# A change to a kernel

A Trainium2 kernel in raw Bass for eight cores. Each change is traced through the code before it is run; then its result is given, and at the end why.

## The inputs

From the reference program:

~~~python
kernel_name = 'mk_xattn_seq_d2_seqx_r2_32ed6f'
~~~

The reference program's inputs, by name, type and shape, before any split over the cores:

~~~text
x: float32 [16, 256, 512]
ctx_1024: float32 [16, 256, 512]
mask_Bx1x1xS2_if1: int32 [16, 1, 1, 256]
mask_Bx1xSxS2_if1: int32 [16, 1, 256, 256]
L0_xattn_wq: float32 [512, 1024]
L0_xattn_wk: float32 [512, 1024]
L0_xattn_wv: float32 [512, 1024]
L0_xattn_wo: float32 [1024, 512]
L0_xattn_norm_w: float32 [512]
L1_xattn_sa_wq: float32 [512, 512]
L1_xattn_sa_bq: float32 [512]
L1_xattn_sa_wk: float32 [512, 512]
L1_xattn_sa_bk: float32 [512]
L1_xattn_sa_wv: float32 [512, 512]
L1_xattn_sa_bv: float32 [512]
L1_xattn_sa_wo: float32 [512, 512]
L1_xattn_sa_bo: float32 [512]
L1_xattn_ca_wq: float32 [512, 512]
L1_xattn_ca_bq: float32 [512]
L1_xattn_ca_wk: float32 [512, 512]
L1_xattn_ca_bk: float32 [512]
L1_xattn_ca_wv: float32 [512, 512]
L1_xattn_ca_bv: float32 [512]
L1_xattn_ca_wo: float32 [512, 512]
L1_xattn_ca_bo: float32 [512]
L1_xattn_ffn_w1: float32 [2048, 512]
L1_xattn_ffn_b1: float32 [2048]
L1_xattn_ffn_w2: float32 [512, 2048]
L1_xattn_ffn_b2: float32 [512]
L1_xattn_ln1_g: float32 [512]
L1_xattn_ln1_b: float32 [512]
L1_xattn_ln2_g: float32 [512]
L1_xattn_ln2_b: float32 [512]
L1_xattn_ln3_g: float32 [512]
L1_xattn_ln3_b: float32 [512]
~~~

## The kernel

This version passes the check below. Parts that the changes do not touch are left out, as marked.

~~~python
from contextlib import ExitStack
import concourse.bass as bass
from concourse import mybir
ALU = mybir.AluOpType
ACT = mybir.ActivationFunctionType
AX = mybir.AxisListType
F32 = mybir.dt.float32
F32R = mybir.dt.float32r
I32 = mybir.dt.int32
P = 128
D = 512
S = 256
H = 16
B = 2
CORES = 8
KC = D // P
TB = S // P
UF = 256
CU = UF // P
PIECE = KC * UF
LO = PIECE
F = 2048
NG = F // UF
RMS_EPS = 1e-6
LN_EPS = 1e-5
MASKED = -1e30
RSQRT_SEED = float(0x5F3759DF)
RSQRT_STEPS = 3
RSQRT_OPS = 2 + 4 * RSQRT_STEPS
L0, SA, CA, FFN = range(4)
HEAD = {L0: 64, SA: 32, CA: 32}
HU = {n: UF // d for n, d in HEAD.items()}
ITEMS = ([(L0, 0, 0), (L0, 0, 1), (L0, 1, 0), (L0, 1, 1), (L0, 2, 0), (L0, 3, 0), (L0, 2, 1), (L0, 3, 1)]
         + [(layer, u, b) for layer in (SA, CA) for b in range(B) for u in range(H * 32 // UF)])
NI = len(ITEMS)
G0 = [sum(HU[ITEMS[m][0]] for m in range(i)) for i in range(NI + 1)]
NH = G0[NI]
UNIT = [{L0: 0, SA: 4, CA: 6}[layer] + u for layer, u, _ in ITEMS]
KINDS = ("q", "k", "v", "wo")
def last_item(layer, b):
    return max(i for i in range(NI) if ITEMS[i][0] == layer and ITEMS[i][2] == b)
def first_of_unit(i):
    return i == UNIT.index(UNIT[i])
def item_of(g):
    return max(i for i in range(NI) if G0[i] <= g)
W_NAMES = [(kind, n) for n in range(8) for kind in KINDS] + [(f, g) for g in range(NG) for f in ("w1", "w2")]
NEARLY = 6
EARLY = 2
NSPLIT = 4
FILL = 6
FIRST_LOADS = "p0 p1 p2 p3 cols p4 x0 p5 p6 p7 x1"
PLAN = """
# ... lines 53 to 166 left out
LAYER_NAME = {"sa": SA, "ca": CA, "ffn": FFN}
HEAD_STAGES = {"s": "scores", "e": "exp", "t": "tr", "a": "att", "f": "fill"}
def entry(token):
    name, _, part = token.lstrip("+*").partition(".")
    half = name[-1] if name[-1] in "ab" else ""
    name = name[:len(name) - len(half)]
    kind = name.rstrip("0123456789")
    n = name[len(kind):]
    if token[0] in "+*":
        return ("piece", (kind + n, int(part)) if part else (kind, int(n)))
    if half:
        return ("job", (kind, int(n)), "ab".index(half))
    if kind in HEAD_STAGES:
        return (HEAD_STAGES[kind], int(n))
    if kind == "wo":
        return ("job", ("wo", int(n), int(part)), None)
    if kind == "nv":
        return ("job", ("nv", int(n)), None)
    if kind in LAYER_NAME:
        return ("job", ("xT", LAYER_NAME[kind], int(n), int(part)), None)
    if kind == "ln":
        return ("ln", part, int(n))
    if kind == "res":
        return ("res", LAYER_NAME[part[:-1]], int(part[-1]))
    if kind == "m":
        return ("merge", int(n), int(part))
    if kind == "zero":
        return ("zero", int(n), int(part))
    if kind == "mask":
        return ("mask", LAYER_NAME[part[:-1]], int(part[-1]))
    return (kind, int(n))
SCHEDULE = [entry(token) for token in PLAN.split()]
JOBS = []
# ... lines 200 to 202 left out
JOB = {name: n for n, name in enumerate(JOBS)}
JOB_HI = {}
for _n, _name in enumerate(JOBS):
    JOB_HI[_name] = sum(x[0] not in ("wo", "nv") for x in JOBS[:_n + 1])
PIECES = [e[1] for e in SCHEDULE if e[0] == "piece"]
NPC = len(PIECES)
NSTAGE = 3
WARM_UP = 40
DVE_LO = {entry(token)[1] for token in PLAN.split() if token[0] == "*"}
LN_LAST = 5
LAST_OPS = 4
SPLIT = set(PIECES[:NSPLIT])
def hi_count(p, half):
    return sum(2 if x in SPLIT else 1 for x in PIECES[:p]) + (half + 1 if PIECES[p] in SPLIT else 1)
def lo_count(name, half=1):
    mine = [x for x in PIECES if (x in DVE_LO) == (name in DVE_LO)]
    return sum(2 if x in SPLIT else 1 for x in mine[:mine.index(name)]) + (half + 1 if name in SPLIT else 1)
def pack_row_groups(layer):
    return P // HEAD[layer]
def pack_count(i, r):
    per = {L0: 0, SA: 3, CA: 3}
    return sum(per[ITEMS[m][0]] for m in range(i + 1) if r < pack_row_groups(ITEMS[m][0]))
PARTS = ((0, 0), (0, 1), (1, 0))
def matmul3(pe, out, lhs, rhs, first, last):
    for n, (a, b) in enumerate(PARTS):
        mm = pe.matmul(out, lhs[a], rhs[b], start=first and n == 0, stop=last and n == 2)
    return mm
def rsqrt_ops(eng, v, r, t, chain):
    chain(eng.tensor_scalar(r.bitcast(I32), v.bitcast(I32), -0.5, RSQRT_SEED, ALU.mult, ALU.add))
    chain(eng.tensor_scalar(v, v, -0.5, None, ALU.mult))
    for _ in range(RSQRT_STEPS):
        chain(eng.tensor_tensor(t, r, r, ALU.mult))
        chain(eng.tensor_tensor(t, t, v, ALU.mult))
        chain(eng.tensor_scalar(t, t, 1.5, None, ALU.add))
        chain(eng.tensor_tensor(r, r, t, ALU.mult))
def chain_on(eng, s, base):
    done = [0]
    def chain(ins):
        done[0] += 1
        ins.then_inc(s, 1)
        eng.wait_ge(s, base + done[0])
    return chain
def wait_from(eng, s, n):
    if n > 0:
        eng.wait_ge(s, n)
COL_NW = 0
COL_BIAS = {(layer, kind): KC + (3 * n + m) * KC for n, layer in enumerate((SA, CA)) for m, kind in enumerate("qkv")}
COL_B1 = KC + 6 * KC
NCOL = COL_B1 + F // P
def decoder(nc, x, acts, w, cols, rows, mask_k, mask_qk, out):
    with ExitStack() as ctx:
        def sb(name, shape, dt=F32):
            return ctx.enter_context(nc.sbuf_tensor(name, shape, dt))
        def ps(name):
            return ctx.enter_context(nc.psum_tensor(name, [P, 512], F32))
        def sem(name):
            return ctx.enter_context(nc.semaphore(name))
        ring = sb("ring", [P, 2, 4, 2 * PIECE], F32R)
        S_W = 2 * PIECE
        V_AT = 4 * S_W
        V_W = {layer: HU[layer] * P for layer in HEAD}
        region = sb("region", [P, V_AT + TB * V_W[SA]], F32R)
# ... lines 265 to 267 left out
        pT = [sb(f"pT_{n}", [P, 2, TB, S], F32R) for n in ("hi", "lo")]
        oT = [sb(f"oT_{n}", [P, CU, S], F32R) for n in ("hi", "lo")]
        probs = sb("probs", [P, 3, TB, S])
        X = [sb(f"x{b}", [P, TB, D]) for b in range(B)]
# ... lines 272 to 284 left out
        rstd = sb("rstd", [P, B, TB])
        rtmp = sb("rtmp", [P, B, TB])
        stats = sb("stats", [P, TB, 6])
        mv = sb("mv", [P, TB, 2])
        ve = sb("ve", [P, TB])
        root = sb("root", [P, TB + 1])
        shift = sb("shift", [P, 1])
        rs = sb("rs", [P, TB])
        ntmp = sb("ntmp", [P, TB])
        early = pack[:, 0, 0:2 * PIECE].rearrange("p (n m c t) -> p n m c t", n=2, m=EARLY, c=CU)
        def hidden_parts(m):
            return [early[:, part, m] if m < EARLY else pT[part][:, m % 2] for part in range(2)]
        def hidden_raw(m):
            return mask_raw[:, :, :].bitcast(F32) if m < EARLY else probs[:, m % 2, :, :]
        scores_ps = [ps("scores0"), ps("scores1")]
        probsT_ps = [ps("probsT0"), ps("probsT1")]
        out_ps = [ps("out0"), ps("out1")]
        job_ps = [ps("job0"), ps("job1")]
        y_ps = [scores_ps, probsT_ps]
# ... lines 304 to 315 left out
        s_job = sem("s_job")
# ... lines 317 to 329 left out
        s_merged = sem("s_merged")
# ... lines 331 to 337 left out
        s_y = sem("s_y")
        s_yadd = sem("s_yadd")
        s_bn = sem("s_bn")
        s_stats = sem("s_stats")
        s_ln = sem("s_ln")
        s_rs = sem("s_rs")
        s_center = sem("s_center")
        s_normed = sem("s_normed")
        s_last = sem("s_last")
        s_sqrt = sem("s_sqrt")
        s_last_gain = sem("s_last_gain")
        s_last_shift = sem("s_last_shift")
        s_fin = sem("s_fin")
        stages = [(stage[:, n, :], s_w[n]) for n in range(NSTAGE)] + [
            (rows_sb[:, :, :, :].rearrange("p n r f -> p (n r f)")[:, n * PIECE:(n + 1) * PIECE], s_early[n])
            for n in range(NEARLY - NSTAGE)]
        def stage_of(p):
            if p < NEARLY:
                return *stages[p], 16
            return *stages[p % NSTAGE], 16 * ((p - NEARLY) // NSTAGE + 2)
        def S_view(n):
            return [region[:, n * S_W + part * LO:n * S_W + part * LO + PIECE].rearrange("p (c t) -> p c t", c=KC)
                    for part in range(2)]
        def source(kind, i):
            layer, _, b = ITEMS[i]
            if layer == L0:
                return 2 * b + (kind != "q")
            return 1 if layer == CA and kind != "q" else 0
        def v_windows(i):
            layer = ITEMS[i][0]
            size = TB * V_W[layer]
            if layer == L0:
                at = V_AT + i % 2 * size
            else:
                at = V_AT if i % 2 else 2 * S_W
            return region[:, at:at + size].rearrange("p (t w) -> p t w", t=TB)
        def v_columns(part, i, side=None):
            flat = v_windows(i).rearrange("p t (c w) -> p (t c) w", c=CU)
            if HEAD[ITEMS[i][0]] == 64:
                cols = flat.rearrange("p g (x e) -> p g x e", e=64)
                return cols[:, :, 0:4:3] if part == 0 else cols[:, :, 1:3]
            cols = flat.rearrange("p g (x e) -> p g x e", e=32)
            if part == 0:
                return cols[:, :, 0:16:5]
            return cols[:, :, 2:8:5] if side == 0 else cols[:, :, 8:14:5]
        def ring_slot(kind, n):
            return ring[:, n % 2, KINDS.index(kind), :]
# ... lines 385 to 389 left out
        FFN_ORDER = [(f, g) for g in range(NG) for f in ("w1", "w2")]
        def piece_dest(name):
            kind, n = name
            if kind in ("xT", "cT", "cT2"):
                at = 2 * n if kind == "xT" else 2 * n + 1 if kind == "cT" else 1
                flat = region[:, at * S_W:(at + 1) * S_W]
            elif kind in KINDS:
                flat = ring_slot(kind, n)
            else:
                flat = ffn_places[FFN_ORDER.index(name)]
            return [flat[:, part * LO:part * LO + PIECE] for part in range(2)]
        def wide(flat, name):
            return flat.rearrange("p (c f) -> p c f", c=CU if name[0] in ("wo", "w2") else KC)
        def weights(name):
            return [wide(x, name) for x in piece_dest(name)]
        def qk_view(i):
            if ITEMS[i][0] == L0:
                return pack[:, i % 2, 0:4 * CU * S].rearrange("p (n c t) -> p n c t", n=4, c=CU)
            return nat
        def pack_view(i):
            return pack[:, i % 2, :].rearrange("p (n h t) -> p n h t", n=2, h=8)
        def wait_packed(eng, i):
            for r in range(pack_row_groups(ITEMS[i][0])):
                eng.wait_ge(s_pack[r], 16 * pack_count(i, r))
# ... lines 414 to 445 left out
        def wait_weights(eng, name, half=1):
            eng.wait_ge(s_wlo_dve if name in DVE_LO else s_wlo_pool, lo_count(name, half))
        def ln_batch(k):
            return k % 2
        block = ctx.enter_context(nc.Block())
        @block.sync
        def _(sp):
            def load_piece(p):
                if p >= NEARLY:
                    before = p - NSTAGE if p >= NEARLY + NSTAGE else p - NEARLY
                    wait_weights(sp, PIECES[before])
                kind, n = PIECES[p]
                if kind in ("xT", "cT", "cT2"):
                    src = acts[n, 0 if kind == "xT" else 1]
                else:
                    src = w[W_NAMES.index((kind, n))]
                place, loaded, _ = stage_of(p)
                sp.dma_start(place, src).then_inc(loaded, 16)
            def load_mask(layer, b):
                if layer == SA:
                    sp.dma_start(mask_raw[:, :, :], mask_qk[b, 0].rearrange("(t p) k -> p t k", p=P)).then_inc(s_m, 16)
                else:
                    sp.dma_start(mask_raw[:, 0, :], mask_k[b, 0, 0].partition_broadcast(P)).then_inc(s_m, 16)
            def load_rows(n):
                sp.dma_start(rows_sb[:, n % 2, :, :], rows[n].partition_broadcast(P)).then_inc(s_rows[n % 2], 16)
# ... lines 471 to 482 left out
            for e in SCHEDULE:
# ... lines 484 to 487 left out
                elif e == ("scores", G0[4]):
                    for name in PIECES[NSTAGE:NEARLY]:
                        wait_weights(sp, name)
                    load_rows(0)
                    load_rows(1)
                    sp.wait_ge(s_sumsq, B)
                    load_mask(*masks.pop(0))
                elif e[0] == "mask" and masks:
                    sp.wait_ge(s_mask, 4 - len(masks))
                    load_mask(*masks.pop(0))
                elif e[0] == "job" and e[2] == 1 and e[1][0] in "qk":
# ... lines 499 to 505 left out
                    if layer == L0 or not both:
                        continue
                    sp.wait_ge(s_job_done, JOB[e[1]] + 1)
                    wait_from(sp, s_scores, G0[i - 1] if i >= 2 else 0)
                    for r in range(pack_row_groups(layer)):
                        src = nat[r * d:(r + 1) * d, :, :, :]
# ... lines 512 to 514 left out
                        for a, b in moves:
                            sp.dma_start(a.bitcast(F32), b.bitcast(F32)).then_inc(s_pack[r], 16)
                elif e[:2] == ("ln", "stats") and e[2] == 2:
                    sp.wait_ge(s_fin, 2 * TB)
                    load_rows(2)
                elif e[:2] == ("ln", "scale") and e[2] >= 4:
                    b = ln_batch(e[2])
                    for t in range(TB):
                        if e[2] < LN_LAST:
                            sp.wait_ge(s_fin, TB * e[2] + t + 1)
                        elif t == 0:
                            sp.wait_ge(s_last_shift, 1)
                        else:
                            sp.wait_ge(s_fin, TB * e[2] + 1)
                        sp.dma_start(out_v[b, :, t], X[b][:, t, :]).then_inc(s_store, 16)
            sp.wait_ge(s_store, 16 * B * TB)
        @block.tensor
        def _(pe):
            def transposes(bank, tiles):
                for n, tile in enumerate(tiles):
                    tr = pe.transpose(bank[:, n * P:(n + 1) * P], tile, ident[:, :])
                return tr
            def job(name, half):
# ... lines 538 to 587 left out
                elif kind == "xT":
# ... lines 589 to 591 left out
                    else:
                        pe.wait_ge(s_fin, TB * (2 * (layer - CA) + b + 1))
                    mm = transposes(bank, [X[b][:, t, c * P:(c + 1) * P] for c in (2 * n2, 2 * n2 + 1)
                                           for t in range(TB)])
                else:
# ... lines 597 to 609 left out
                    if half == 0:
                        return
                mm.then_inc(s_job, 1)
            def ffn_tile(n, t):
                b, g = divmod(n, NG)
                wt = weights(("w2", g))
                for c in range(CU):
                    mm = matmul3(pe, y_ps[b][t][:, :], [s[:, c, t * P:(t + 1) * P] for s in hidden_parts(n)],
                                 [s[:, c, :] for s in wt], g == 0 and c == 0, g == NG - 1 and c == CU - 1)
                mm.then_inc(s_y, 1)
            def ffn_out(n):
                b, g = divmod(n, NG)
                pe.wait_ge(s_job_done, JOB[("h", n)] + 1)
                if b == 0:
                    wait_weights(pe, ("w2", g))
                if g == 0:
                    if b == 0:
                        pe.wait_ge(s_exp, NH)
                    else:
                        pe.wait_ge(s_pT_lo, NH)
                if n == 2 * NG - 2:
                    ffn_tile(n, 0)
                elif n == 2 * NG - 1:
                    ffn_tile(n, 0)
                    for m in (n - 1, n):
                        ffn_tile(m, 1)
                else:
                    for t in range(TB):
                        ffn_tile(n, t)
            def scores_of_two(g, i, c):
                if c == 0:
                    pe.wait_ge(s_job_done, max(JOB[("q", i)], JOB[("k", i)]) + 1)
                wait_from(pe, s_exp, g)
                qk = qk_view(i)
                for t in range(TB):
                    for n, (a, b) in enumerate(PARTS):
                        for r in range(2):
# ... lines 647 to 649 left out
                            if t == TB - 1 and n == 2:
                                mm.then_inc(s_scores, 1)
            def scores(g):
                i = item_of(g)
# ... lines 654 to 666 left out
                for t in range(TB):
                    into = bank[:, t * S:(t + 1) * S]
                    mm = pe.matmul(into, pk[0:96, 0, slot, t * P:(t + 1) * P], pk[0:96, 1, slot, :],
                                   start=True, stop=True)
                mm.then_inc(s_scores, 1)
            def transpose_probs(g):
                pe.wait_ge(s_exp, g + 1)
                wait_from(pe, s_pT_lo, g - 1)
                transposes(probsT_ps[g % 2], [probs[:, g % 3, t, kb * P:(kb + 1) * P] for kb in range(TB)
                                              for t in range(TB)]).then_inc(s_probsT, 1)
# ... lines 677 to 694 left out
            def fill(n):
                for _ in range(FILL):
                    if n % 2:
                        pe.matmul(out_ps[1][:, 0:P], ident[:, :].bitcast(F32R), ident[:, :].bitcast(F32R),
                                  start=True, stop=True)
                    else:
                        transposes(out_ps[1], [ident[:, :]])
# ... lines 702 to 716 left out
        def xT_dest(name):
            _, layer, b, n = name
            return [s[:, 2 * n:2 * n + 2, :] for s in S_view(3 * b if layer == FFN else 0)]
        def two(bank):
            return bank[:, :].rearrange("p (c t) -> p c t", c=2)
        def v_bank(bank, i):
            return bank[:, :].rearrange("p (g x e) -> p g x e", g=TB * CU, e=HEAD[ITEMS[i][0]])
        def both_sides(c):
            for side in range(2):
                here, there = slice(64 * side, 64 * side + 64), slice(64 - 64 * side, 128 - 64 * side)
                yield here, out_ps[c][here, side * S:(side + 1) * S], out_ps[c][there, side * S:(side + 1) * S]
        def bias_col(layer, kind, i, c):
            at = COL_BIAS[(layer, kind)] + ITEMS[i][1] * CU + c
            return cols_sb[:, at:at + 1]
        @block.scalar
        def _(act):
# ... lines 733 to 751 left out
            def job(name):
                kind = name[0]
                if kind in ("wo", "nv"):
                    return
                n = JOB[name]
                bank = job_ps[n % 2]
                act.wait_ge(s_job, n + 1)
                if kind in ("q", "k"):
                    i = name[1]
                    layer = ITEMS[i][0]
                    if layer == L0:
                        wait_from(act, s_scores, G0[i - 1] if i >= 2 else 0)
                    elif ITEMS[i - 1][0] != L0:
                        wait_packed(act, i - 1)
                    hi = qk_view(i)[:, 0 if kind == "q" else 2, :, :]
                    if layer == L0:
                        ins = act.activation(hi, two(bank), ACT.Copy)
                    else:
                        for c in range(CU):
                            ins = act.activation(hi[:, c, :], bank[:, c * S:(c + 1) * S], ACT.Identity,
                                                 bias=bias_col(layer, kind, i, c))
                elif kind == "v":
                    i = name[1]
                    wait_from(act, s_pv, G0[i - 1] if i >= 2 else 0)
                    if ITEMS[i][0] != L0:
                        act.wait_ge(s_zero, 2 if i % 2 == 0 else 4)
                    ins = act.activation(v_columns(0, i), v_bank(bank, i), ACT.Copy)
                elif kind == "xT":
                    ins = act.activation(xT_dest(name)[0], two(bank), ACT.Copy)
                else:
                    m = name[1]
                    g = m % NG
                    if m < EARLY:
                        act.wait_ge(s_scores, G0[NI - 1])
                        act.wait_ge(s_mask, 2 * B)
                        if m:
                            act.wait_ge(s_job_done, JOB[("h", m - 1)] + 1)
                    elif m < EARLY + 2:
                        act.wait_ge(s_probsT, NH - 1 + m % 2)
                        act.wait_ge(s_pv, NH - 1 + m % 2)
                    else:
                        act.wait_ge(s_y, 2 * (m - 1))
                        act.wait_ge(s_job_done, JOB[("h", m - 2)] + 1)
                    for c in range(CU):
                        b1 = cols_sb[:, COL_B1 + g * CU + c:COL_B1 + g * CU + c + 1]
                        act.activation(hidden_raw(m)[:, c, :], bank[:, c * S:(c + 1) * S], ACT.Relu, bias=b1)
                        ins = act.activation(hidden_parts(m)[0][:, c, :], bank[:, c * S:(c + 1) * S], ACT.Relu, bias=b1)
                ins.then_inc(s_job_hi, 1)
# ... lines 800 to 812 left out
            def probsT_hi(g):
                act.wait_ge(s_probsT, g + 1)
                wait_from(act, s_pv, g - 1)
                act.activation(pT[0][:, g % 2, :, :], two(probsT_ps[g % 2]), ACT.Copy).then_inc(s_pT_hi, 1)
            def take_low(i, c):
                act.wait_ge(s_pv, (G0[i] * (1 - c) + G0[i + 1] * (1 + c)) // 2)
                wait_from(act, s_merged, CU * (i - 1) + c + 1 if i else 0)
                for here, _, low in both_sides(c):
                    ins = act.activation(o_low[here, c, :], low, ACT.Copy)
                ins.then_inc(s_low, 1)
            def unit_output(i):
                layer = ITEMS[i][0]
                act.wait_ge(s_job_done, JOB[("nv", i)] + 1)
                if i:
                    act.wait_ge(s_job, JOB[("wo", i - 1, TB - 1)] + 1)
                if layer == L0:
                    ins = act.activation(oT[0][:, :, :], o_sum[:, i % 2, :, :], ACT.Copy)
                else:
                    for c in range(CU):
                        ins = act.activation(oT[0][:, c, :], o_sum[:, i % 2, c, :], ACT.Identity,
                                             bias=bias_col(layer, "v", i, c))
                ins.then_inc(s_o_hi, 1)
            def last_roots(k):
                act.activation(root[:, TB:TB + 1], ident[:, 0:1], ACT.Sqrt)
                for t in range(TB):
                    act.wait_ge(s_last, t * (LAST_OPS + 1) + 1)
                    act.activation(root[:, t:t + 1], ve[:, t:t + 1], ACT.Sqrt, scale=-2.0).then_inc(s_sqrt, 1)
                    if t == 0:
                        act.wait_ge(s_last, LAST_OPS + 1)
                        y = X[ln_batch(k)][:, 0, :]
                        act.activation(y, y, ACT.Identity, bias=shift[:, 0:1], scale=rs[:, 0:1]).then_inc(s_normed, 1)
            p = 0
            for e in SCHEDULE:
                if e[0] == "piece":
                    piece_hi(p)
                    p += 1
                elif e[0] == "job" and e[2] != 0:
# ... lines 850 to 860 left out
        def piece_lo(eng, p, done):
# ... lines 862 to 876 left out
            else:
                if name in SPLIT:
                    first = slice(0, PIECE // 2)
                    eng.tensor_tensor(lo[:, first], raw[:, first], hi[:, first], ALU.subtract).then_inc(done, 1)
                    eng.wait_ge(s_whi, hi_count(p, 1))
                rest = slice(PIECE // 2 if name in SPLIT else 0, PIECE)
                ins = eng.tensor_tensor(lo[:, rest], raw[:, rest], hi[:, rest], ALU.subtract)
            ins.then_inc(done, 1)
        LN_OPS = 1 + RSQRT_OPS
        def ln_row(k, n):
            return rows_sb[:, (k // 2) % 2, n, :]
        def wait_rows(eng, layer):
            n = layer - SA
            eng.wait_ge(s_rows[n % 2], 16 * (n // 2 + 1))
        @block.gpsimd
        def _(pool):
            pool.memset(ident[:, :], 0.0).then_inc(s_ident, 1)
            pool.wait_ge(s_ident, 1)
            pool.affine_select(out=ident[:, :].bitcast(F32R), in_=ident[:, :], compare_op=ALU.not_equal, fill=1.0,
                               base=0, pattern=[[-1, P]], channel_multiplier=1).then_inc(s_ident, 1)
            def inverse_rms(b):
                pool.wait_ge(s_sumsq, b + 1)
                rsqrt_ops(pool, sumsq[:, b, :], rstd[:, b, :], rtmp[:, b, :], chain_on(pool, s_rms, b * RSQRT_OPS))
            def residual(layer, b):
                wait_rows(pool, layer)
                pool.wait_ge(s_job, JOB[("xT", layer, b, 1)] + 1)
                row = rows_sb[:, (layer - SA) % 2, 0, :].unsqueeze(1).to_broadcast([P, TB, D])
                pool.tensor_tensor(X[b][:, :, :], X[b][:, :, :], row, ALU.add).then_inc(s_res, 1)
            def spread_inverse(i):
                layer = ITEMS[i][0]
                pool.wait_ge(s_inv, i + 1)
                if i:
                    pool.wait_ge(s_job, JOB[("nv", i - 1)] + 1)
                pool.tensor_copy(inv_rep[:, :].rearrange("p (t h e) -> p t h e", t=TB, e=HEAD[layer]),
                                 inv_sum[:, i % 2, :, 0:HU[layer]].unsqueeze(3).to_broadcast([P, TB, HU[layer], HEAD[layer]])
                                 ).then_inc(s_inv_rep, 1)
            def zero(buf, t):
                if buf == 0:
                    pool.wait_ge(s_job, JOB[("v", 7)] + 1)
                    pool.wait_ge(s_job, JOB[("q", 7)] + 1)
                else:
                    pool.wait_ge(s_pv, G0[8])
                pool.memset(v_windows(8 + buf)[:, t, :].bitcast(F32), 0.0).then_inc(s_zero, 1)
            def ln_rsqrt(k):
                chain = chain_on(pool, s_ln, k * LN_OPS)
                pool.wait_ge(s_stats, k + 1)
                wait_from(pool, s_fin, TB * k)
                chain(pool.tensor_scalar(ve[:, :], mv[:, :, 1], LN_EPS, None, ALU.add))
                rsqrt_ops(pool, ve[:, :], rs[:, :], ntmp[:, :], chain)
                pool.sem_inc(s_rs, 1)
            def finish_first_tile(k):
                y = X[ln_batch(k)][:, 0, :]
                wait_rows(pool, SA + k // 2)
                pool.wait_ge(s_normed, 1)
                pool.tensor_tensor(y, y, ln_row(k, 1), ALU.mult).then_inc(s_last_gain, 1)
                pool.wait_ge(s_last_gain, 1)
                pool.tensor_tensor(y, y, ln_row(k, 2), ALU.add).then_inc(s_last_shift, 1)
            p = 0
            for e in SCHEDULE:
                if e[0] == "piece":
                    if e[1] not in DVE_LO:
                        piece_lo(pool, p, s_wlo_pool)
                    p += 1
                elif e[0] == "rms":
                    inverse_rms(e[1])
                elif e[0] == "rep":
                    spread_inverse(e[1])
                elif e[0] == "res":
                    residual(e[1], e[2])
                elif e[0] == "zero":
                    zero(e[1], e[2])
                elif e[0] == "ln" and e[1] == "rsqrt":
                    if e[2] == LN_LAST:
                        finish_first_tile(e[2])
                    else:
                        ln_rsqrt(e[2])
        @block.vector
        def _(dve):
            def job(name):
                kind = name[0]
                n = JOB[name]
                bank = job_ps[n % 2]
                if kind == "wo":
                    _, i, t = name
                    layer, u, b = ITEMS[i]
                    y = X[b][:, t, :]
                    if layer == L0:
                        dve.wait_ge(s_x[b], 16)
                    elif t == 0:
                        dve.wait_ge(s_res, 2 * (layer - SA) + b + 1)
                    dve.wait_ge(s_job, n + 1)
                    dve.wait_ge(s_job_done, n)
                    dve.tensor_tensor(y, y, bank[:, :], ALU.add).then_inc(s_job_done, 1)
                    return
                if kind == "nv":
                    i = name[1]
                    dve.wait_ge(s_merged, CU * (i + 1))
                    dve.wait_ge(s_job, n + 1)
                    dve.wait_ge(s_job_done, n)
                    dve.tensor_tensor(o_sum[:, i % 2, :, :], two(bank), o_sum[:, i % 2, :, :], ALU.mult).then_inc(s_job_done, 1)
                    return
                dve.wait_ge(s_job_hi, JOB_HI[name])
                if kind in ("q", "k"):
                    i = name[1]
                    layer = ITEMS[i][0]
                    at = 0 if kind == "q" else 2
                    hi, lo = qk_view(i)[:, at, :, :], qk_view(i)[:, at + 1, :, :]
                    if layer == L0:
                        ins = dve.tensor_tensor(lo, two(bank), hi, ALU.subtract)
                    else:
                        for c in range(CU):
                            ins = dve.scalar_tensor_tensor(out=lo[:, c, :], in0=bank[:, c * S:(c + 1) * S],
                                                           scalar=bias_col(layer, kind, i, c), in1=hi[:, c, :],
                                                           op0=ALU.add, op1=ALU.subtract)
                elif kind == "v":
                    i = name[1]
                    if ITEMS[i][0] == L0:
                        ins = dve.tensor_tensor(v_columns(1, i), v_bank(bank, i), v_columns(0, i), ALU.subtract)
                    else:
                        for side in range(2):
                            heads = slice(2 * side, 2 * side + 2)
                            ins = dve.tensor_tensor(v_columns(1, i, side), v_bank(bank, i)[:, :, heads],
                                                    v_columns(0, i)[:, :, heads], ALU.subtract)
                elif kind == "xT":
                    hi, lo = xT_dest(name)
                    ins = dve.tensor_tensor(lo, two(bank), hi, ALU.subtract)
                else:
                    hi, lo = hidden_parts(name[1])
                    ins = dve.tensor_tensor(lo, hidden_raw(name[1]), hi, ALU.subtract)
                ins.then_inc(s_job_done, 1)
            def sum_squares(b):
                dve.wait_ge(s_x[b], 16)
                wait_from(dve, s_sumsq, b)
                for t, unused in enumerate((mask_add[:, :, :], mask_raw[:, :, :].bitcast(F32))):
                    squares = unused.rearrange("p t s -> p (t s)")
                    ins = dve.tensor_tensor_reduce(out=squares, in0=X[b][:, t, :], in1=X[b][:, t, :], scale=1.0 / D,
                                                   scalar=RMS_EPS, op0=ALU.mult, op1=ALU.add,
                                                   accum_out=sumsq[:, b, t:t + 1])
                ins.then_inc(s_sumsq, 1)
            def convert_mask(layer, b):
                n = 2 * (layer - SA) + b
                dve.wait_ge(s_m, 16 * (n + 1))
                wait_from(dve, s_max, G0[8 + 2 * n])
                mt = TB if layer == SA else 1
                dve.tensor_scalar(mask_add[:, 0:mt, :], mask_raw[:, 0:mt, :], 0.0, MASKED, ALU.is_equal,
                                  ALU.mult).then_inc(s_mask, 1)
                dve.wait_ge(s_mask, n + 1)
            def maxima(g):
# ... lines 1025 to 1027 left out
                if layer == L0:
                    if g in (0, G0[1]):
                        dve.wait_ge(s_rms, (b + 1) * RSQRT_OPS)
                    dve.wait_ge(s_scores, g + 1)
                    dve.tensor_reduce(raw_max[:, hb, :], two(bank), AX.X, ALU.max, negate=True).then_inc(s_rawmax, 1)
                    dve.wait_ge(s_rawmax, g + 1)
                    dve.tensor_tensor(neg_max[:, hb, :], raw_max[:, hb, :], rstd[:, b, :], ALU.mult).then_inc(s_max, 1)
                    return
                dve.wait_ge(s_scores, g + 1)
# ... lines 1037 to 1042 left out
            def inverse(i):
                heads = HU[ITEMS[i][0]]
                dve.wait_ge(s_exp, G0[i + 1])
                wait_from(dve, s_inv_rep, i - 1)
                dve.reciprocal(inv_sum[:, i % 2, :, 0:heads], row_sum[:, i % 2, :, 0:heads]).then_inc(s_inv, 1)
            def probsT_lo(g):
                dve.wait_ge(s_pT_hi, g + 1)
                dve.tensor_tensor(pT[1][:, g % 2, :, :], two(probsT_ps[g % 2]), pT[0][:, g % 2, :, :],
                                  ALU.subtract).then_inc(s_pT_lo, 1)
            def merge(i, c):
                dve.wait_ge(s_low, CU * i + c + 1)
                wait_from(dve, s_o, i - 1)
                for here, high, _ in both_sides(c):
                    ins = dve.tensor_tensor(o_sum[here, i % 2, c, :], high, o_low[here, c, :], ALU.add)
                ins.then_inc(s_merged, 1)
            def unit_output(i):
                layer = ITEMS[i][0]
                dve.wait_ge(s_o_hi, i + 1)
                if layer == L0:
                    ins = dve.tensor_tensor(oT[1][:, :, :], o_sum[:, i % 2, :, :], oT[0][:, :, :], ALU.subtract)
                else:
                    for c in range(CU):
                        ins = dve.scalar_tensor_tensor(out=oT[1][:, c, :], in0=o_sum[:, i % 2, c, :],
                                                       scalar=bias_col(layer, "v", i, c), in1=oT[0][:, c, :],
                                                       op0=ALU.add, op1=ALU.subtract)
                ins.then_inc(s_o, 1)
            def add_ffn(b, t):
                dve.wait_ge(s_y, TB * ((b + 1) * NG - 1) + t + 1 if b == 0 else TB * (2 * NG - 1 + t))
                dve.tensor_tensor(X[b][:, t, :], X[b][:, t, :], y_ps[b][t][:, :], ALU.add).then_inc(s_yadd, 1)
                dve.wait_ge(s_yadd, TB * b + t + 1)
            def ln_stats(k):
                b = ln_batch(k)
                wait_from(dve, s_center, k)
                wait_from(dve, s_rs, k)
                if k >= 4:
                    dve.wait_ge(s_res, 4 + b + 1)
                if k == LN_LAST:
                    last_norm(k)
                    return
                for t in range(TB):
                    if k < 4:
                        dve.wait_ge(s_job_done, JOB[("wo", last_item(SA + k // 2, b), t)] + 1)
                    else:
                        add_ffn(b, t)
                    dve.bn_stats(stats[:, t, :], X[b][:, t, :]).then_inc(s_bn, 1)
                dve.wait_ge(s_bn, TB * (k + 1))
                for t in range(TB):
                    ins = dve.bn_aggr(mv[:, t, :], stats[:, t, :])
                ins.then_inc(s_stats, 1)
            def last_norm(k):
                wait_rows(dve, SA + k // 2)
                dve.wait_ge(s_fin, TB * k)
                for t in range(TB):
                    y = X[ln_batch(k)][:, t, :]
                    add_ffn(ln_batch(k), t)
                    dve.bn_stats(stats[:, t, :], y).then_inc(s_bn, 1)
                    dve.wait_ge(s_bn, TB * k + t + 1)
                    dve.bn_aggr(mv[:, t, :], stats[:, t, :]).then_inc(s_stats, 1)
                    dve.wait_ge(s_stats, k + t + 1)
                    chain = chain_on(dve, s_last, t * (LAST_OPS + 1))
                    v, r, h = ve[:, t:t + 1], rs[:, t:t + 1], ntmp[:, t:t + 1]
                    chain(dve.tensor_scalar(v, mv[:, t, 1:2], LN_EPS, -0.5, ALU.add, ALU.mult))
                    if t == TB - 1:
                        dve.scalar_tensor_tensor(out=y, in0=y, scalar=mv[:, t, 0:1], in1=ln_row(k, 1),
                                                 op0=ALU.subtract, op1=ALU.mult).then_inc(s_center, 1)
                    dve.wait_ge(s_sqrt, t + 1)
                    chain(dve.reciprocal(r, root[:, t:t + 1]))
                    chain(dve.scalar_tensor_tensor(out=h, in0=r, scalar=r, in1=v, op0=ALU.mult, op1=ALU.mult))
                    chain(dve.scalar_tensor_tensor(out=r, in0=h, scalar=1.5, in1=r, op0=ALU.add, op1=ALU.mult))
                    if t == 0:
                        dve.scalar_tensor_tensor(out=shift[:, 0:1], in0=mv[:, 0, 0:1], scalar=-1.0, in1=r,
                                                 op0=ALU.mult, op1=ALU.mult).then_inc(s_last, 1)
                dve.wait_ge(s_center, k + 1)
                dve.scalar_tensor_tensor(out=y, in0=y, scalar=r, in1=ln_row(k, 2),
                                         op0=ALU.mult, op1=ALU.add).then_inc(s_fin, 1)
            def ln_center(k):
                wait_rows(dve, SA + k // 2)
                dve.wait_ge(s_stats, k + 1)
                for t in range(TB):
                    y = X[ln_batch(k)][:, t, :]
                    ins = dve.scalar_tensor_tensor(out=y, in0=y, scalar=mv[:, t, 0:1], in1=ln_row(k, 1),
                                                   op0=ALU.subtract, op1=ALU.mult)
                ins.then_inc(s_center, 1)
            def ln_scale(k):
                dve.wait_ge(s_rs, k + 1)
                dve.wait_ge(s_center, k + 1)
                for t in range(TB):
                    y = X[ln_batch(k)][:, t, :]
                    dve.scalar_tensor_tensor(out=y, in0=y, scalar=rs[:, t:t + 1], in1=ln_row(k, 2),
                                             op0=ALU.mult, op1=ALU.add).then_inc(s_fin, 1)
            p = 0
            for e in SCHEDULE:
# ... lines 1135 to 1163 left out
def build_program(nc, shapes):
    args = {name: nc.dram_tensor(f"in_{name}", shape, mybir.dt.from_np(dtype), kind="ExternalInput").ap()
            for name, (shape, dtype) in shapes.items()}
    out = nc.dram_tensor("out", shapes["x"][0], F32, kind="ExternalOutput").ap()
    decoder(nc, args["x"], args["acts"], args["w"], args["cols"], args["rows"], args["mask_k"], args["mask_qk"], out)
# ... lines 1169 to 1173 left out
    def by_rows(m, chunks):
        return m.reshape(chunks, P, -1).transpose(1, 0, 2).reshape(P, -1)
    def column(v):
        return v.reshape(-1, P).T
# ... lines 1178 to 1190 left out
    cols = np.concatenate([column(a["L0_xattn_norm_w"])]
                          + [column(a[f"L1_xattn_{t}_b{k}"]) for t in ("sa", "ca") for k in "qkv"]
                          + [column(a["L1_xattn_ffn_b1"])], axis=1)
# ... lines 1194 to 1196 left out
    for core in range(CORES):
# ... lines 1198 to 1209 left out
~~~

## The check

Each version is built for the chip and then run in the instruction-level simulator with its race detector on. The run must end, and the outputs must be finite and agree with the reference within bounds. A version can fail by a data race, a semaphore race, a deadlock, NaN or inf, wrong values, a read of memory that it has not written, or a refusal by the build. The simulator fills memory that was never written with NaN and refuses most reads of bytes that still belong to an earlier tile.

## Change 1, to the kernel above

~~~diff
--- before.py
+++ after.py
@@ -211,6 +211,7 @@
 DVE_LO = {entry(token)[1] for token in PLAN.split() if token[0] == "*"}
 LN_LAST = 5
 LAST_OPS = 4
+LAST_SPLIT = 3
 SPLIT = set(PIECES[:NSPLIT])
 def hi_count(p, half):
     return sum(2 if x in SPLIT else 1 for x in PIECES[:p]) + (half + 1 if PIECES[p] in SPLIT else 1)
@@ -288,12 +289,21 @@
         mv = sb("mv", [P, TB, 2])
         ve = sb("ve", [P, TB])
         root = sb("root", [P, TB + 1])
-        shift = sb("shift", [P, 1])
         rs = sb("rs", [P, TB])
         ntmp = sb("ntmp", [P, TB])
         early = pack[:, 0, 0:2 * PIECE].rearrange("p (n m c t) -> p n m c t", n=2, m=EARLY, c=CU)
+        spare = region[:, 0:S_W].rearrange("p (n m c t) -> p n m c t", n=2, m=2, c=CU)
+        def hidden_place(m):
+            if m < EARLY:
+                return "early", m % 2
+            return "spare" if m >= NG + 2 and m % 4 >= 2 else "pT", m % 2
+        def hidden_before(m):
+            return max((n for n in range(m) if hidden_place(n) == hidden_place(m)), default=None)
         def hidden_parts(m):
-            return [early[:, part, m] if m < EARLY else pT[part][:, m % 2] for part in range(2)]
+            places = {"early": [early[:, part, m % 2] for part in range(2)],
+                      "pT": [pT[part][:, m % 2] for part in range(2)],
+                      "spare": [spare[:, part, m % 2] for part in range(2)]}
+            return places[hidden_place(m)[0]]
         def hidden_raw(m):
             return mask_raw[:, :, :].bitcast(F32) if m < EARLY else probs[:, m % 2, :, :]
         scores_ps = [ps("scores0"), ps("scores1")]
@@ -342,11 +352,9 @@
         s_ln = sem("s_ln")
         s_rs = sem("s_rs")
         s_center = sem("s_center")
-        s_normed = sem("s_normed")
         s_last = sem("s_last")
         s_sqrt = sem("s_sqrt")
-        s_last_gain = sem("s_last_gain")
-        s_last_shift = sem("s_last_shift")
+        s_y_half = sem("s_y_half")
         s_fin = sem("s_fin")
         stages = [(stage[:, n, :], s_w[n]) for n in range(NSTAGE)] + [
             (rows_sb[:, :, :, :].rearrange("p n r f -> p (n r f)")[:, n * PIECE:(n + 1) * PIECE], s_early[n])
@@ -520,12 +528,7 @@
                 elif e[:2] == ("ln", "scale") and e[2] >= 4:
                     b = ln_batch(e[2])
                     for t in range(TB):
-                        if e[2] < LN_LAST:
-                            sp.wait_ge(s_fin, TB * e[2] + t + 1)
-                        elif t == 0:
-                            sp.wait_ge(s_last_shift, 1)
-                        else:
-                            sp.wait_ge(s_fin, TB * e[2] + 1)
+                        sp.wait_ge(s_fin, TB * e[2] + t + 1)
                         sp.dma_start(out_v[b, :, t], X[b][:, t, :]).then_inc(s_store, 16)
             sp.wait_ge(s_store, 16 * B * TB)
         @block.tensor
@@ -613,9 +616,15 @@
             def ffn_tile(n, t):
                 b, g = divmod(n, NG)
                 wt = weights(("w2", g))
-                for c in range(CU):
-                    mm = matmul3(pe, y_ps[b][t][:, :], [s[:, c, t * P:(t + 1) * P] for s in hidden_parts(n)],
-                                 [s[:, c, :] for s in wt], g == 0 and c == 0, g == NG - 1 and c == CU - 1)
+                last = n == 2 * NG - 1 and t == TB - 1
+                for bank, cols in ((y_ps[b][t], slice(0, D // 2)), (out_ps[0], slice(D // 2, D))) if last else (
+                        (y_ps[b][t], slice(0, D)),):
+                    for c in range(CU):
+                        mm = matmul3(pe, bank[:, cols], [s[:, c, t * P:(t + 1) * P] for s in hidden_parts(n)],
+                                     [s[:, c, cols] for s in wt], (g == 0 or bank is out_ps[0]) and c == 0,
+                                     g == NG - 1 and c == CU - 1)
+                    if last and bank is not out_ps[0]:
+                        mm.then_inc(s_y_half, 1)
                 mm.then_inc(s_y, 1)
             def ffn_out(n):
                 b, g = divmod(n, NG)
@@ -627,12 +636,12 @@
                         pe.wait_ge(s_exp, NH)
                     else:
                         pe.wait_ge(s_pT_lo, NH)
-                if n == 2 * NG - 2:
+                if n >= 2 * NG - LAST_SPLIT:
                     ffn_tile(n, 0)
-                elif n == 2 * NG - 1:
-                    ffn_tile(n, 0)
-                    for m in (n - 1, n):
-                        ffn_tile(m, 1)
+                    if n == 2 * NG - 1:
+                        pe.wait_ge(s_merged, CU * NI)
+                        for m in range(2 * NG - LAST_SPLIT, 2 * NG):
+                            ffn_tile(m, 1)
                 else:
                     for t in range(TB):
                         ffn_tile(n, t)
@@ -790,7 +799,11 @@
                         act.wait_ge(s_probsT, NH - 1 + m % 2)
                         act.wait_ge(s_pv, NH - 1 + m % 2)
                     else:
-                        act.wait_ge(s_y, 2 * (m - 1))
+                        before = hidden_before(m)
+                        if before is None:
+                            act.wait_ge(s_job, JOB[("h", NG - 1)] + 1)
+                        else:
+                            act.wait_ge(s_y, TB * (before + 1))
                         act.wait_ge(s_job_done, JOB[("h", m - 2)] + 1)
                     for c in range(CU):
                         b1 = cols_sb[:, COL_B1 + g * CU + c:COL_B1 + g * CU + c + 1]
@@ -835,12 +848,8 @@
             def last_roots(k):
                 act.activation(root[:, TB:TB + 1], ident[:, 0:1], ACT.Sqrt)
                 for t in range(TB):
-                    act.wait_ge(s_last, t * (LAST_OPS + 1) + 1)
+                    act.wait_ge(s_last, t * LAST_OPS + 1)
                     act.activation(root[:, t:t + 1], ve[:, t:t + 1], ACT.Sqrt, scale=-2.0).then_inc(s_sqrt, 1)
-                    if t == 0:
-                        act.wait_ge(s_last, LAST_OPS + 1)
-                        y = X[ln_batch(k)][:, 0, :]
-                        act.activation(y, y, ACT.Identity, bias=shift[:, 0:1], scale=rs[:, 0:1]).then_inc(s_normed, 1)
             p = 0
             for e in SCHEDULE:
                 if e[0] == "piece":
@@ -924,13 +933,6 @@
                 chain(pool.tensor_scalar(ve[:, :], mv[:, :, 1], LN_EPS, None, ALU.add))
                 rsqrt_ops(pool, ve[:, :], rs[:, :], ntmp[:, :], chain)
                 pool.sem_inc(s_rs, 1)
-            def finish_first_tile(k):
-                y = X[ln_batch(k)][:, 0, :]
-                wait_rows(pool, SA + k // 2)
-                pool.wait_ge(s_normed, 1)
-                pool.tensor_tensor(y, y, ln_row(k, 1), ALU.mult).then_inc(s_last_gain, 1)
-                pool.wait_ge(s_last_gain, 1)
-                pool.tensor_tensor(y, y, ln_row(k, 2), ALU.add).then_inc(s_last_shift, 1)
             p = 0
             for e in SCHEDULE:
                 if e[0] == "piece":
@@ -945,11 +947,8 @@
                     residual(e[1], e[2])
                 elif e[0] == "zero":
                     zero(e[1], e[2])
-                elif e[0] == "ln" and e[1] == "rsqrt":
-                    if e[2] == LN_LAST:
-                        finish_first_tile(e[2])
-                    else:
-                        ln_rsqrt(e[2])
+                elif e[0] == "ln" and e[1] == "rsqrt" and e[2] != LN_LAST:
+                    ln_rsqrt(e[2])
         @block.vector
         def _(dve):
             def job(name):
@@ -1067,7 +1066,7 @@
                                                        op0=ALU.add, op1=ALU.subtract)
                 ins.then_inc(s_o, 1)
             def add_ffn(b, t):
-                dve.wait_ge(s_y, TB * ((b + 1) * NG - 1) + t + 1 if b == 0 else TB * (2 * NG - 1 + t))
+                dve.wait_ge(s_y, TB * (NG - 1) + t + 1 if b == 0 else TB * 2 * NG - LAST_SPLIT)
                 dve.tensor_tensor(X[b][:, t, :], X[b][:, t, :], y_ps[b][t][:, :], ALU.add).then_inc(s_yadd, 1)
                 dve.wait_ge(s_yadd, TB * b + t + 1)
             def ln_stats(k):
@@ -1089,32 +1088,41 @@
                 for t in range(TB):
                     ins = dve.bn_aggr(mv[:, t, :], stats[:, t, :])
                 ins.then_inc(s_stats, 1)
+            def add_last(y, bank, cols):
+                dve.tensor_tensor(y[:, cols], y[:, cols], bank[:, cols], ALU.add).then_inc(s_yadd, 1)
             def last_norm(k):
+                b = ln_batch(k)
                 wait_rows(dve, SA + k // 2)
                 dve.wait_ge(s_fin, TB * k)
                 for t in range(TB):
-                    y = X[ln_batch(k)][:, t, :]
-                    add_ffn(ln_batch(k), t)
-                    dve.bn_stats(stats[:, t, :], y).then_inc(s_bn, 1)
-                    dve.wait_ge(s_bn, TB * k + t + 1)
-                    dve.bn_aggr(mv[:, t, :], stats[:, t, :]).then_inc(s_stats, 1)
+                    y = X[b][:, t, :]
+                    if t == 0:
+                        add_ffn(b, t)
+                        dve.bn_stats(stats[:, t, :], y).then_inc(s_bn, 1)
+                    else:
+                        dve.wait_ge(s_y_half, 1)
+                        add_last(y, y_ps[b][t], slice(0, D))
+                        dve.wait_ge(s_yadd, TB * b + t + 1)
+                        dve.bn_stats(stats[:, 0, :], y[:, 0:D // 2]).then_inc(s_bn, 1)
+                        dve.wait_ge(s_y, TB * 2 * NG)
+                        add_last(y, out_ps[0], slice(D // 2, D))
+                        dve.wait_ge(s_yadd, TB * b + t + 2)
+                        dve.bn_stats(stats[:, 1, :], y[:, D // 2:D]).then_inc(s_bn, 1)
+                    dve.wait_ge(s_bn, TB * k + 1 + 2 * t)
+                    dve.bn_aggr(mv[:, t, :], stats[:, 0:t + 1, :]).then_inc(s_stats, 1)
                     dve.wait_ge(s_stats, k + t + 1)
-                    chain = chain_on(dve, s_last, t * (LAST_OPS + 1))
+                    chain = chain_on(dve, s_last, t * LAST_OPS)
                     v, r, h = ve[:, t:t + 1], rs[:, t:t + 1], ntmp[:, t:t + 1]
                     chain(dve.tensor_scalar(v, mv[:, t, 1:2], LN_EPS, -0.5, ALU.add, ALU.mult))
-                    if t == TB - 1:
-                        dve.scalar_tensor_tensor(out=y, in0=y, scalar=mv[:, t, 0:1], in1=ln_row(k, 1),
-                                                 op0=ALU.subtract, op1=ALU.mult).then_inc(s_center, 1)
+                    dve.scalar_tensor_tensor(out=y, in0=y, scalar=mv[:, t, 0:1], in1=ln_row(k, 1),
+                                             op0=ALU.subtract, op1=ALU.mult).then_inc(s_center, 1)
                     dve.wait_ge(s_sqrt, t + 1)
                     chain(dve.reciprocal(r, root[:, t:t + 1]))
                     chain(dve.scalar_tensor_tensor(out=h, in0=r, scalar=r, in1=v, op0=ALU.mult, op1=ALU.mult))
                     chain(dve.scalar_tensor_tensor(out=r, in0=h, scalar=1.5, in1=r, op0=ALU.add, op1=ALU.mult))
-                    if t == 0:
-                        dve.scalar_tensor_tensor(out=shift[:, 0:1], in0=mv[:, 0, 0:1], scalar=-1.0, in1=r,
-                                                 op0=ALU.mult, op1=ALU.mult).then_inc(s_last, 1)
-                dve.wait_ge(s_center, k + 1)
-                dve.scalar_tensor_tensor(out=y, in0=y, scalar=r, in1=ln_row(k, 2),
-                                         op0=ALU.mult, op1=ALU.add).then_inc(s_fin, 1)
+                    dve.wait_ge(s_center, k + t + 1)
+                    dve.scalar_tensor_tensor(out=y, in0=y, scalar=r, in1=ln_row(k, 2),
+                                             op0=ALU.mult, op1=ALU.add).then_inc(s_fin, 1)
             def ln_center(k):
                 wait_rows(dve, SA + k // 2)
                 dve.wait_ge(s_stats, k + 1)
~~~

### Trace

1. Hunks in order.
- `LAST_SPLIT = 3` is added.
- `shift` goes; `spare` (region 0:S_W), `hidden_place` and `hidden_before` arrive, and `hidden_parts` is rewritten.
- `s_normed`, `s_last_gain` and `s_last_shift` go; `s_y_half` arrives.
- SP stores wait on `s_fin` only.
- `ffn_tile` splits the last tile between `y_ps[1][1]` and `out_ps[0]`.
- `ffn_out` defers three second tiles.
- Act's h job waits by `hidden_before`.
- `last_roots` loses its normalisation.
- Pool loses `finish_first_tile`.
- `add_ffn` gets new `s_y` counts.
- `last_norm` is rewritten, touching `stats`, `s_bn`, `s_yadd`, `s_last`, `s_center`, `s_fin`.

2. Hidden placement. NG = 2048/256 = 8, so m runs 0..15. `"spare" if m >= NG + 2 and m % 4 >= 2` selects 10, 11, 14 and 15. Slots 0 and 1 are early; 2..9, 12 and 13 are pT by parity. `spare` holds 2·2·2·256 = 2048 elements and S_W = 2·4·256 = 2048, so it fits. Part 0 is region 0:1024 and part 1 is 1024:2048, inside S_view(0).

3. Who else uses S_view(0)? `S_view(3 * b if layer == FFN else 0)` puts batch 0's FFN input there and batch 1's in S_view(3). Its last readers are h0..h7. For m = 10, `hidden_before` finds nothing, so Act waits `s_job >= JOB[("h", NG - 1)] + 1`. That increment sits on h7's matmul, and the Trainium skill says matmuls complete in program order. The DVE low write follows `s_job_hi`. Could an FFN weight live in slot 0? The `ffn_places` lines are left out. Every w1 piece up to g = 7 must coexist with the batch 0 input there; w2 of a late g loaded after h7 could only be excluded by the unseen lines.

4. Reuse waits: m = 4 has before 2, `s_y >= 6`, as in the old `2 * (m - 1)`. m = 9: before 7, 16. m = 12: before 8, 18. m = 13: before 9, 20. m = 14: before 10, 22. m = 15: before 11, 24. m = 2 and 3 keep the EARLY + 2 branch. All thresholds lie within n ≤ 11, where both tiles are issued in order, so `s_y = 2(n+1)` means tile n is done. `hidden_raw` still alternates over probs and keeps `s_job_done` for h(m-2).

5. Deferred tiles. n = 0..12 give `s_y` 26. n = 13, 14, 15 with t = 0 give 27, 28, 29; then the t = 1 tiles give 30, 31, 32. These read hidden 13 (pT 1), 14 (spare 0) and 15 (spare 1), three distinct places with no later writer. Does any wait need a deferred tile too early? Act's highest is 24, so no cycle appears. `add_ffn(1, 0)` waits 32 - 3 = 29, exactly the last t = 0 tile. Batch 0 waits 14 + t + 1 = 15 and 16, the two tiles of n = 7.

6. The split tile. For n = 15, t = 1 the first pass writes `y_ps[1][1]` columns 0:256 without start, extending the sum; its last matmul raises `s_y_half`. The second pass writes `out_ps[0]` columns 256:512 with start at c = 0, and its last matmul raises `s_y` to 32. So `y_ps[1][1]` columns 256:512 hold n = 8..14 only, and `out_ps[0]` holds n = 15's share. Is a half lost or counted twice? `add_last(y, y_ps[b][t], slice(0, D))` adds all of the first bank, then `add_last(y, out_ps[0], slice(D // 2, D))` adds the rest. The sum is complete.

7. Bank conflicts. While DVE reads `y_ps[1][1]`, which is `probsT_ps[1]`, PE writes `out_ps[0]`, another bank. Earlier readers of `out_ps[0]` are Act's `take_low` and DVE's `merge`. PE waits `s_merged >= CU * NI`, and each merge waits on `s_low`, so both readers are finished. `fill` uses `out_ps[1]`. The right half of `y_ps[1][1]` gets no stop over its own columns; the Trainium skill states that last_mm has no observable effect and that a synchronised read inside a group is allowed. The bank does receive a stop on its left half.

8. DVE counters at k = 5. `s_yadd` is 2 after batch 0; t = 0 makes 3 (wait 3), then 4 (wait TB·1 + 1 + 1 = 4), then 5 (wait 5). `s_bn` is 10 after k = 4; t = 0 makes 11 (wait 11), t = 1 makes 12 and 13 (wait 10 + 1 + 2 = 13). `s_stats` is 5, then 6 and 7, waited as k + t + 1. `s_center` is 5, then 6 and 7, waited as k + t + 1. `s_fin` is 10, then 11 and 12, which SP waits on one by one.

9. Is `stats[:, 0, :]` overwritten while still needed at t = 1? The t = 0 `bn_aggr` was awaited by `s_stats >= 6` first. Slot 1's reader from k = 4 is covered too. `stats[:, 0:t + 1, :]` takes one group of 512, then two groups of 256: equal-sized halves, each with its six statistics. Both are finished at 13. Whether the builder takes the three-dimensional input is not printed; [P, 1 or 2, 6] is contiguous and every slot was written.

10. Root handshake. The chain has four operations per t, base 0 then 4. Act waits 1, then 5, each the `tensor_scalar` writing `ve`. `s_sqrt` goes 1, 2. With v = -0.5(var + eps), scale -2 restores var + eps; reciprocal r followed by r·(1.5 + r²v) is the Newton step. The final operation multiplies the centred, gained y by r and adds row 2, which is right for both tiles now.

11. Removed waits. The `s_normed`, gain and shift handshakes served only tile 0's Act and Pool path, and all printed users are gone. DVE now does that path, with its own `wait_rows` and `s_center` waits. Pool's k = 4 use of `ve`, `rs` and `ntmp` ends before `s_rs >= 5`, awaited in `ln_stats(5)`. X[1] is past its residual by `s_res >= 6`. Tile 0's store overlaps only work on tile 1's disjoint bytes. The Act and DVE dispatch lines are left out.

12. The printed lines leave counts, banks and lifetimes consistent. The riskiest new access is Act's write of h10 into S_view(0), closed by `act.wait_ge(s_job, JOB[("h", NG - 1)] + 1)`. Residual doubts are the unseen `ffn_places` and the simulator's view of the half-stopped bank. A pass is expected.

Verdict before the run: it passes the check (chance of passing: 82 in 100).

### Result

The version passed the check.

## Why change 1 passed

A near version failed with a data race:

~~~text
PsumBankConflict: PSUM bank conflict (core 0): DVE READ(probsT1) and the earlier PE WRITE(probsT1) both use PSUM bank 3, partitions 0-31, and nothing orders them: the earlier instruction is PE instruction #3190 and engine DVE is only synchronized with PE instructions through #3184.
Prior Instruction I-4240 :  PE Matmult out=[dt.float32@probsT1_set+256:[[512, 128], [1, 256]]] in=[dt.float32r@region_set+8960:[[10240, 128], [1, 256]], dt.float32r@region_set+1920:[[10240, 128], [1, 128]]] start_tensor_calc=False stop_tensor_calc=True tile_size=(128, 128) tile_position=(0, 0)  update:S[s_y]++1
[cut]
~~~

From that version to this one:

~~~diff
--- before.py
+++ after.py
@@ -617,12 +617,12 @@
                 b, g = divmod(n, NG)
                 wt = weights(("w2", g))
-                halves = 2 if n == 2 * NG - 1 and t == TB - 1 else 1
-                for h in range(halves):
-                    cols = slice(h * D // halves, (h + 1) * D // halves)
+                last = n == 2 * NG - 1 and t == TB - 1
+                for bank, cols in ((y_ps[b][t], slice(0, D // 2)), (out_ps[0], slice(D // 2, D))) if last else (
+                        (y_ps[b][t], slice(0, D)),):
                     for c in range(CU):
-                        mm = matmul3(pe, y_ps[b][t][:, cols], [s[:, c, t * P:(t + 1) * P] for s in hidden_parts(n)],
-                                     [s[:, c, cols] for s in wt], g == 0 and c == 0,
-                                     g == NG - 1 and c == CU - 1 and h == halves - 1)
-                    if h < halves - 1:
+                        mm = matmul3(pe, bank[:, cols], [s[:, c, t * P:(t + 1) * P] for s in hidden_parts(n)],
+                                     [s[:, c, cols] for s in wt], (g == 0 or bank is out_ps[0]) and c == 0,
+                                     g == NG - 1 and c == CU - 1)
+                    if last and bank is not out_ps[0]:
                         mm.then_inc(s_y_half, 1)
                 mm.then_inc(s_y, 1)
@@ -640,4 +640,5 @@
                     ffn_tile(n, 0)
                     if n == 2 * NG - 1:
+                        pe.wait_ge(s_merged, CU * NI)
                         for m in range(2 * NG - LAST_SPLIT, 2 * NG):
                             ffn_tile(m, 1)
@@ -1088,13 +1089,6 @@
                     ins = dve.bn_aggr(mv[:, t, :], stats[:, t, :])
                 ins.then_inc(s_stats, 1)
-            def last_half(b, y, h):
-                cols = slice(h * D // 2, (h + 1) * D // 2)
-                if h == 0:
-                    dve.wait_ge(s_y_half, 1)
-                else:
-                    dve.wait_ge(s_y, TB * 2 * NG)
-                dve.tensor_tensor(y[:, cols], y[:, cols], y_ps[b][TB - 1][:, cols], ALU.add).then_inc(s_yadd, 1)
-                dve.wait_ge(s_yadd, TB * (b + 1) + h)
-                dve.bn_stats(stats[:, h, :], y[:, cols]).then_inc(s_bn, 1)
+            def add_last(y, bank, cols):
+                dve.tensor_tensor(y[:, cols], y[:, cols], bank[:, cols], ALU.add).then_inc(s_yadd, 1)
             def last_norm(k):
                 b = ln_batch(k)
@@ -1107,6 +1101,12 @@
                         dve.bn_stats(stats[:, t, :], y).then_inc(s_bn, 1)
                     else:
-                        last_half(b, y, 0)
-                        last_half(b, y, 1)
+                        dve.wait_ge(s_y_half, 1)
+                        add_last(y, y_ps[b][t], slice(0, D))
+                        dve.wait_ge(s_yadd, TB * b + t + 1)
+                        dve.bn_stats(stats[:, 0, :], y[:, 0:D // 2]).then_inc(s_bn, 1)
+                        dve.wait_ge(s_y, TB * 2 * NG)
+                        add_last(y, out_ps[0], slice(D // 2, D))
+                        dve.wait_ge(s_yadd, TB * b + t + 2)
+                        dve.bn_stats(stats[:, 1, :], y[:, D // 2:D]).then_inc(s_bn, 1)
                     dve.wait_ge(s_bn, TB * k + 1 + 2 * t)
                     dve.bn_aggr(mv[:, t, :], stats[:, 0:t + 1, :]).then_inc(s_stats, 1)
~~~

The easiest place to break was the overlap of DVE's last-tile addition with PE's remaining matmuls. `(out_ps[0], slice(D // 2, D))` keeps it right: after `s_y_half`, PE writes `out_ps[0]` while DVE reads `y_ps[1][1]`, which is `probsT_ps[1]`.

The near version put both halves in `y_ps[b][t][:, cols]` and let DVE add columns 0:256 after `s_y_half`. The message reports a DVE read and PE instruction #3190 in bank 3, with DVE synchronized only through #3184. Those six instructions match the second half: two `c` times three `PARTS`. Its output starts at `probsT1_set+256` and it updates `s_y`. The DVE read is the half-0 addition: its wait on `s_y_half` orders it only behind the first half's last matmul, and the half-1 addition waits for `s_y` at 32.

The deciding rule stands in the message and in the Trainium skill: engines must be ordered per bank and 32-partition quadrant, so disjoint columns do not help.

The borrowed bank is free because `pe.wait_ge(s_merged, CU * NI)` waits for 32 merges, each behind its `s_low`. Dropping that wait was not run. The sum stays whole: the full-width addition takes the right half's tiles 8 to 14, and `out_ps[0]` supplies tile 15. No chip run is shown.

The trace in hindsight. The forecast was right. Step 7 decided it, by separating the bank DVE reads from the bank PE writes; step 6 showed the sum complete. Recounted: `s_y` 26, 29, 32; `s_yadd` 3, 4, 5; `s_bn` 11, 13; `s_fin` 11, 12. Steps 3 and 11 rested partly on left-out lines: `ffn_places` and the dispatch. The pass settles, for the simulator, the `bn_aggr` input of step 9, the unstopped right half of step 7 and the slot-0 reuse of step 3. The near message also fits step 2: 1920 is 1024 + 512 + 256 + 128, the low part of hidden 15 in `spare`. Its moving operand at 8960 is 8192 + 768, so that w2 piece starts at `V_AT`, outside slot 0.

To carry over. When a change lets DVE read part of a matmul result before the last matmuls finish, check that those matmuls write another PSUM bank or another 32-partition quadrant, not merely other columns. Then check that earlier readers of the borrowed bank are waited for and that every partial sum is added once.
